# Stacked graph-attention layers with top-k selection and multi-head attention

A Trainium2 kernel in raw Bass, and a series of changes to it. Each change is traced through the code, then its result is given.

The kernel works on two batch elements at once, one per slot (`SLOTS = 2`); each engine walks an order of stages and runs those listed in its own `stages`. A `work` bank holds `N` fp32 values per partition, and a single matmul may write all of them; 512 nodes give `NT` = 4 row tiles and `HT` = 2 tiles per half; `D` is 256 (`DC` = 2) and there are three `L1K` layers. In each attention layer ACT adds the two scores into `T` (`sums`), DVE masks, reduces and applies the leaky ReLU (`leaky_relu`), ACT takes the exponential (`exp`), and PE transposes the weights. For "L0" and the `L1K` keys the scores are carried negated: DVE folds -1.0 into the weights of the target score once at the start, and `sums` scales the bank by -1.0. Semaphores counted per event and key (`summed`, `max_done`, `lrelu_done`, `neg_max_ready`, `exp_done`) order the engines.

## The inputs

The reference program's inputs, by name, type and shape:

~~~text
x: float32 [16, 512, 256]
adj: int32 [16, 512, 512]
L0_gnn_w: float32 [256, 256]
L0_gnn_a1: float32 [256, 1]
L0_gnn_a2: float32 [256, 1]
L1_gnn_attn_w: float32 [3, 512]
L1_gnn_attn_b: float32 [3]
L1_gnn_W1: float32 [3, 256, 1024]
L1_gnn_b1: float32 [3, 1024]
L1_gnn_W2: float32 [3, 1024, 256]
L1_gnn_b2: float32 [3, 256]
L1_gnn_g1: float32 [3, 256]
L1_gnn_beta1: float32 [3, 256]
L1_gnn_g2: float32 [3, 256]
L1_gnn_beta2: float32 [3, 256]
L2_gnn_W: float32 [256, 256]
L2_gnn_a: float32 [512, 1]
L3_gnn_Wq: float32 [256, 256]
L3_gnn_Wk: float32 [256, 256]
L3_gnn_Wv: float32 [256, 256]
L3_gnn_Wo: float32 [256, 256]
~~~

## The kernel

This version passes the check below. Parts that the changes do not touch are left out, as marked.

~~~python
from contextlib import ExitStack
import concourse.bass as bass
from concourse import mybir
F32 = mybir.dt.float32
BF16 = mybir.dt.bfloat16
F32R = mybir.dt.float32r
I32 = mybir.dt.int32
ALU = mybir.AluOpType
ACT = mybir.ActivationFunctionType
P = 128
MASKED = 1e30
LOWEST = -3e38
HIGHEST = 3e38
EPS = 1e-5
TOPK = 16
ALPHA = {"L0": 0.1, "L1.0": 0.2, "L1.1": 0.2, "L1.2": 0.2, "L2": 0.2}
SLOTS = 2
class Batch:
    def __init__(self, it, ahead):
        self.it, self.ahead = it, ahead
    def times(self, count, plus=0):
        return self.it * count + (self.ahead * count + plus)
    def next(self):
        return Batch(self.it, self.ahead + 1)
# ... lines 25 to 35 left out
    def value(self, it, key, n=0):
        return it.times(self.per_batch, self.first + self.places[key][n] + 1)
def build(nc, x, adj, w0, a01, a02, attn_w, attn_b, w1, b1, w2, b2, g1, beta1, g2, beta2,
          w2g, a2g, wq, wk, wv, wo, out):
    B, N, D = x.shape
    L, _, F = w1.shape
    NT = N // P
    DC = D // P
    FC = F // P
    FQ = FC // 4
    HN = N // 2
    HT = NT // 2
    NH = 8
    DK = D // NH
    HPC = P // DK
    DA = D + 2
    PAIRS = B // SLOTS
    L1K = [f"L1.{l}" for l in range(L)]
    GRAPH = ["L0", "L2"]
    ATT = ["L0"] + L1K + ["L2"]
    UNITS = [(m, half, r) for m in range(DC) for half in range(2) for r in range(HPC)]
    NU = len(UNITS)
    GROUPS = NU // HPC
    RING = 3
    HALF = [
# ... lines 61 to 125 left out
    with ExitStack() as ctx:
        def sb(name, shape, dt=F32):
            return ctx.enter_context(nc.sbuf_tensor(name, shape, dt))
        def pair(name, shape, dt=F32):
            return [sb(f"{name}_{s}", shape, dt) for s in range(SLOTS)]
        def sem(name):
            return ctx.enter_context(nc.semaphore(name))
        def signal(name, events, first=0):
            return Events([sem(f"{name}_{s}") for s in range(SLOTS)], events, first)
# ... lines 135 to 161 left out
        HX = pair("HX", [P, NT, D])
        X = pair("X", [P, NT, D])
        X1 = pair("X1", [P, NT, D])
        R = pair("R", [P, NT, D])
        XT = pair("XT", [P, DC, N])
        V = pair("V", [P, NT, DA])
        T = pair("T", [P, NT, N])
        PT = pair("PT", [P, NT, N])
# ... lines 170 to 195 left out
        def score_tile(s, u, i):
            place = u % 4
            return (T[s] if place < 2 else PT[s])[:, place % 2 * HT + i, :]
        def weight_tile(s, t):
            return rows_of((HX[s] if t < HT else X[s])[:])[:, t % HT, :]
        work = [[ctx.enter_context(nc.psum_tensor(f"work_{s}_{i}", [P, N], F32)) for i in range(2)]
                for s in range(SLOTS)]
        acc = [[ctx.enter_context(nc.psum_tensor(f"acc_{s}_{i}", [P, HT, D], F32)) for i in range(2)]
# ... lines 204 to 219 left out
        uses += [("xT0 L3", DC), ("v0 L3", HT), ("xT1 L3", DC), ("v1 L3", HT), ("q L3", DC), ("k L3", DC)]
        uses += [("scores u0", HT)]
        for u in range(NU):
            uses += [(f"scores u{u + 1}", HT)] if u + 1 < NU else []
            uses += [(f"pT u{u}", HT)]
            uses += {2 * HPC: [("rdenT m0", 1)], 2 * HPC + 1: [("rden m0", 1)],
                     NU - 1: [("rdenT m1", 1), ("rden m1", 1)]}.get(u, [])
        turn = Events(None, uses)
        assert turn.per_batch % 2 == 0
        per_bank = turn.per_batch // 2
        filled = [[sem(f"filled_{s}_{i}") for i in range(2)] for s in range(SLOTS)]
        evacuated = [[sem(f"evacuated_{s}_{i}") for i in range(2)] for s in range(SLOTS)]
        acc_uses = ["L0"] + [k + c for k in L1K for c in ("", " ffn")] + ["L2", "heads", "L3"]
        acc_filled = [signal(f"acc_filled{h}", [(k, 1) for k in acc_uses]) for h in range(2)]
        acc_evacuated = [signal(f"acc_evacuated{h}", [(k, 1) for k in acc_uses], first=1) for h in range(2)]
        neg_max_ready = signal("neg_max_ready", [(k, NT) for k in ATT])
        summed = signal("summed", [(k, NT) for k in ATT])
        max_done = signal("max_done", [(k, NT) for k in ATT])
        neg_row_ready = signal("neg_row_ready", [("L2", NT)])
        min_done = signal("min_done", [(f"u{u}", 1) for u in range(NU)])
        edge_step = signal("edge_step", [("L0", 2)])
        topk_step = signal("topk_step", [("L2", 3 * NT)])
        lrelu_done = signal("lrelu_done", [(k, NT) for k in ATT])
        exp_done = signal("exp_done", [(k, NT) for k in ATT] + [(f"u{u}", HT) for u in range(NU)])
        split = signal("split", [("q", DC), ("k", DC)])
        stacked = [signal(f"stacked{i}", [(f"u{u}", 4 * 16) for u in range(i, NU, RING)]) for i in range(RING)]
        k_stacked = [signal(f"k_stacked{i}", [(f"u{u}", 4 * 16) for u in range(i, NU, RING)]) for i in range(RING)]
        kept = signal("kept", [("L2", NT)])
        rden_ready = signal("rden_ready", [(k, 2) for k in ATT] + [("m0", 1), ("m1", 1)])
        elu_done = signal("elu_done", [(k, 2) for k in GRAPH])
        norms = [("L0", 2)] + [(k + c, 2) for k in L1K for c in (" h", " x")][:-1]
        norms += [(L1K[-1] + " x", 1), ("L1", 1)] * 2 + [("L2", 2), ("L3", 2)]
        sum_ready = signal("sum_ready", norms)
        stats_ready = signal("stats_ready", norms)
# ... lines 254 to 260 left out
        x1_shifted = signal("x1_shifted", [("L1", 1)])
        def hold(eng, name="vector"):
            eng.sem_inc(held[name], 1)
        class Use:
            def __init__(self, s, it, key, n=0):
# ... lines 266 to 268 left out
                self.turn = it.times(per_bank, i // 2 + 1)
        def target_score(s, key, t):
            return s12[s][:, t, 0:1] if key in L1K else V[s][:, t, D:D + 1]
        def tiles(half):
            return range(half * HT, (half + 1) * HT)
        def half_rows(half):
            return slice(half * HT, (half + 1) * HT)
        SOURCE = {"L0": HX, "L1.0": X1, "L1.1": X, "L1.2": X, "L2": X1, "L3": X1}
        MADE_BY = {"L1.0": "L0", "L2": "L1", "L3": "L2"}
        def walk(it, order, stages):
            for s, ahead, stage, key in order:
                if stage in stages:
                    stages[stage](s, Batch(it, ahead), key)
        N_LOADS = 6 + L * (2 * DC + 7 + 5) + 4
        N_CONSTS = 8
        N_FOLDED = 4 * DC + 3 * L + 2
        block = ctx.enter_context(nc.Block())
        @block.sync
        def _(sp):
            n_loads = [0]
            def load(dst, src):
                sp.dma_start(dst, src).then_inc(loaded, 16)
                n_loads[0] += 1
            def load_columns(dst, src):
                sp.dma_start(dst, src.rearrange("(c p) -> p c", p=P), allow_slow_non_contiguous=True)\
                    .then_inc(loaded, 16)
                n_loads[0] += 1
            def load_x(s, it):
                sp.dma_start(HX[s][:], x[it.times(SLOTS, s)].rearrange("(t p) d -> p t d", p=P)).then_inc(x_in.sems[s], 16)
            def row(src):
                return src.rearrange("(o d) one -> o (d one)", o=1)
# ... lines 300 to 352 left out
            def store(half):
                def stage(s, it, key):
                    sp.wait_ge(normed.sems[s], normed.value(it, "L3", half))
                    hold(sp, "sync")
                    there = out[it.times(SLOTS, s)].rearrange("(t p) d -> p t d", p=P)
                    sp.dma_start(there[:, half_rows(half), :], X[s][:, half_rows(half), :]).then_inc(sent.sems[s], 16)
                return stage
            stages = {"load": load_next, "store0": store(0), "store1": store(1)}
# ... lines 361 to 369 left out
        def _(pool):
# ... lines 371 to 373 left out
            for s in range(SLOTS):
                load_adj(s, Batch(0, 0))
            pool.memset(ident[:], 0.0).then_inc(consts, 1)
            pool.memset(no_diag[:], 1.0).then_inc(consts, 1)
            pool.memset(minus_half[:], -0.5).then_inc(consts, 1)
            pool.memset(head_rows[:], 1.0).then_inc(consts, 1)
            pool.wait_ge(consts, 4)
            for m, fill_with in ((ident, 1.0), (no_diag, 0.0)):
                pool.affine_select(out=m[:], in_=m[:], compare_op=ALU.not_equal, fill=fill_with, base=0,
                                   pattern=[[-1, P]], channel_multiplier=1).then_inc(consts, 1)
            pool.affine_select(out=head_rows[:], in_=head_rows[:], compare_op=ALU.is_ge, fill=0.0, base=0,
                               pattern=[[1, P]], channel_multiplier=-DK).then_inc(consts, 1)
            pool.wait_ge(consts, N_CONSTS - 1)
            pool.affine_select(out=head_rows[:], in_=head_rows[:], compare_op=ALU.is_ge, fill=0.0, base=DK - 1,
                               pattern=[[-1, P]], channel_multiplier=DK).then_inc(consts, 1)
            pool.wait_ge(consts, N_CONSTS)
            pool.wait_ge(folded, N_FOLDED)
            def rsqrt(s, it, key, half):
                pool.wait_ge(var_ready.sems[s], var_ready.value(it, key, half))
                pool.tensor_tensor(rstd[s][:, half_rows(half)], var_eps[s][:, half_rows(half)], minus_half[:], ALU.pow)\
                    .then_inc(rstd_ready.sems[s], 1)
            def affine(s, it, key, half, dst, gain, shift):
                l = L1K.index(key[:4])
                at = half_rows(half)
                pool.wait_ge(normed.sems[s], normed.value(it, key, half))
                pool.tensor_tensor(dst[:, at, :], HX[s][:, at, :], gain[:, l:l + 1, :].broadcast_to([P, HT, D]), ALU.mult)\
                    .then_inc(affine_half.sems[s], 1)
                pool.wait_ge(affine_half.sems[s], affine_half.value(it, key, half))
                pool.tensor_tensor(dst[:, at, :], dst[:, at, :], shift[:, l:l + 1, :].broadcast_to([P, HT, D]), ALU.add)\
                    .then_inc(affine_done.sems[s], 1)
            def after_sum(half):
                def stage(s, it, key):
                    rsqrt(s, it, key + " h" if key in L1K else key, half)
                return stage
            def h_affine(half):
                def stage(s, it, key):
                    if key in L1K:
                        affine(s, it, key + " h", half, R[s], g1_sb, c1_sb)
                return stage
            def after_xsum(half):
                def stage(s, it, key):
                    rsqrt(s, it, key + " x", half)
                return stage
            def x_affine(half):
                def stage(s, it, key):
                    if key == L1K[-1]:
                        rsqrt(s, it, "L1", half)
                        return
                    if key == L1K[0] and half == 0:
                        pool.wait_ge(sent.sems[s], it.times(32, 32))
                        hold(pool, "gpsimd")
                    affine(s, it, key + " x", half, X[s], g2_sb, beta2_sb)
                    if key == L1K[0] and half == 1:
                        pool.tensor_tensor(X1[s][:], X1[s][:], beta2_sb[:, L - 1:L, :].broadcast_to([P, NT, D]), ALU.add)\
                            .then_inc(x1_shifted.sems[s], 1)
                return stage
            def load_next(s, it, key):
                if it.is_number(PAIRS - 1):
                    return
                for u in range(NU - RING, NU):
                    pool.wait_ge(k_stacked[u % RING].sems[s], k_stacked[u % RING].value(it, f"u{u}", 4 * 16 - 1))
                    hold(pool, "gpsimd")
                load_adj(s, it.next())
            def stack_keys(u):
                m, half, r = UNITS[u]
                def stage(s, it, key):
                    if u == 0:
                        for c in range(DC):
                            use = Use(s, it, "k L3", c)
                            pool.wait_ge(use.evacuated, use.turn + 1)
                            hold(pool, "gpsimd")
                    elif u >= RING:
                        use = Use(s, it, f"scores u{u - RING}", HT - 1)
                        pool.wait_ge(use.filled, use.turn)
                        hold(pool, "gpsimd")
                    rows = slice(r * DK, (r + 1) * DK)
                    for part, k_part in enumerate((k_hi, k_lo, k_hi, k_lo)):
                        at = slice(part * DK, (part + 1) * DK)
                        pool.dma_start(k4[at, u % RING, :].bitcast(F32), k_part[s][rows, m, :])\
                            .then_inc(k_stacked[u % RING].sems[s], 16)
                return stage
# ... lines 455 to 463 left out
        @block.vector
        def _(dve):
            dve.wait_ge(loaded, 16 * N_LOADS)
            for c in range(DC):
                for half in range(2):
                    dve.tensor_tensor_reduce(X1[half][:, c, :], w0_sb[:, c, 0:D], PT2[:, 0, half, 0:D], 1.0, 0.0,
                                             ALU.mult, ALU.add, w0_sb[:, c, D + half:D + half + 1]).then_inc(folded, 1)
                    dve.tensor_tensor_reduce(X1[half][:, DC + c, :], wg_sb[:, c, 0:D], PT2[:, 0, 2 + half, :],
                                             1.0, 0.0, ALU.mult, ALU.add,
                                             wg_sb[:, c, D + half:D + half + 1]).then_inc(folded, 1)
            for l in range(L):
                dve.tensor_tensor(c1_sb[:, l], c1_sb[:, l], PT2[:, 1, l, 0:D], ALU.add).then_inc(folded, 1)
            dve.memset(ab_sb[:], 0.0).then_inc(folded, 1)
            dve.wait_ge(folded, 4 * DC + L + 1)
            for l in range(L):
                dve.tensor_scalar(ab_sb[:, l, :, 0], PT2[:, 1, 3, l:l + 1].broadcast_to([P, NT]), -1.0, None, ALU.mult)\
                    .then_inc(folded, 1)
                dve.tensor_scalar(aw_sb[:, l, :, 0], aw_sb[:, l, :, 0], -1.0, None, ALU.mult).then_inc(folded, 1)
            dve.tensor_scalar(w0_sb[:, :, D], w0_sb[:, :, D], -1.0, None, ALU.mult).then_inc(folded, 1)
            dve.wait_ge(folded, N_FOLDED)
            dve.wait_ge(consts, N_CONSTS)
            for s in range(SLOTS):
                dve.memset(den[s][:], 0.0).then_inc(evacuated[s][0], 1)
                dve.memset(rden[s][:], 0.0).then_inc(evacuated[s][1], 1)
                dve.memset(edge_nan[s][:], 0.0).then_inc(acc_evacuated[0].sems[s], 1)
                dve.memset(has_edge[s][:], 0.0).then_inc(acc_evacuated[1].sems[s], 1)
            def make_masks(s, it, key):
                dve.wait_ge(adj_in.sems[s], adj_in.value(it, "L0", 15))
                dve.tensor_scalar(pos0[s][:], pos1[s][:], 0.0, MASKED, ALU.is_equal, ALU.mult).then_inc(masked.sems[s], 1)
                dve.wait_ge(masked.sems[s], masked.value(it, "L0", 0))
                dve.tensor_copy(pos1[s][:], pos0[s][:]).then_inc(masked.sems[s], 1)
                dve.wait_ge(masked.sems[s], masked.value(it, "L0", 1))
                for t in range(NT):
                    last = dve.tensor_tensor(pos1[s][:, t, t * P:(t + 1) * P], pos0[s][:, t, t * P:(t + 1) * P],
                                             no_diag[:], ALU.mult)
                last.then_inc(masked.sems[s], 1)
                dve.wait_ge(masked.sems[s], masked.value(it, "L0", 2))
            def x_transposed(half):
                def stage(s, it, key):
                    cols = slice(0, N) if half is None else slice(half * HN, (half + 1) * HN)
                    u = Use(s, it, f"xT {key}" if half is None else f"xT{half} {key}", 1)
                    dve.wait_ge(u.filled, u.turn)
                    there, here = XT[s][:, 1, cols], u.bank[:, 0:cols.stop - cols.start]
                    if key in L1K[1:]:
                        l = L1K.index(key) - 1
                        dve.tensor_scalar(there, here, g2t_sb[:, l, 1:2], beta2t_sb[:, l, 1:2], ALU.mult, ALU.add)\
                            .then_inc(u.evacuated, 1)
                    else:
                        dve.tensor_copy(there, here).then_inc(u.evacuated, 1)
                return stage
            def scores_of_x(s, it, key):
                u = Use(s, it, f"s {key}")
                dve.wait_ge(u.filled, u.turn)
                dve.tensor_tensor(s12[s][:], u.bank[:, 0:NT * 2].rearrange("p (t k) -> p t k", k=2),
                                  ab_sb[:, L1K.index(key)], ALU.add).then_inc(u.evacuated, 1)
            def leaky_relu(half):
                def stage(s, it, key):
                    pos = pos1 if key in L1K else pos0
                    for t in tiles(half):
                        dve.wait_ge(summed.sems[s], summed.value(it, key, t))
                        hold(dve)
                        if key == "L2":
                            dve.tensor_tensor_reduce(T[s][:, t, :], T[s][:, t, :], pos[s][:, t, :], 1.0, LOWEST,
                                                     ALU.subtract, ALU.max, row_max[s][:, t:t + 1]).then_inc(max_done.sems[s], 1)
                        else:
                            dve.tensor_tensor_reduce(T[s][:, t, :], T[s][:, t, :], pos[s][:, t, :], 1.0, HIGHEST,
                                                     ALU.add, ALU.min, neg_row[s][:, t:t + 1]).then_inc(max_done.sems[s], 1)
                    for t in tiles(half):
                        dve.wait_ge(max_done.sems[s], max_done.value(it, key, t))
                        if key == "L2":
                            dve.tensor_scalar(neg_row[s][:, t:t + 1], row_max[s][:, t:t + 1], -1.0, None, ALU.mult)\
                                .then_inc(neg_row_ready.sems[s], 1)
                        dve.scalar_tensor_tensor(T[s][:, t, :], T[s][:, t, :], ALPHA[key], T[s][:, t, :], ALU.mult,
                                                 ALU.max if key == "L2" else ALU.min).then_inc(lrelu_done.sems[s], 1)
                        if key == "L2":
                            dve.wait_ge(neg_row_ready.sems[s], neg_row_ready.value(it, key, t))
                            hold(dve)
                        dve.scalar_tensor_tensor(neg_max[s][:, t:t + 1], neg_row[s][:, t:t + 1], ALPHA[key],
                                                 neg_row[s][:, t:t + 1], ALU.mult, ALU.min).then_inc(neg_max_ready.sems[s], 1)
                    if key == "L0" and half == 1:
                        edges(s, it)
                return stage
            def edges(s, it):
                dve.tensor_scalar(has_edge[s][:], neg_row[s][:], 0.5 * MASKED, None, ALU.is_lt)\
                    .then_inc(edge_step.sems[s], 1)
                dve.wait_ge(edge_step.sems[s], edge_step.value(it, "L0", 0))
                dve.reciprocal(edge_nan[s][:], has_edge[s][:]).then_inc(edge_step.sems[s], 1)
                dve.wait_ge(edge_step.sems[s], edge_step.value(it, "L0", 1))
                dve.tensor_tensor(edge_nan[s][:], edge_nan[s][:], has_edge[s][:], ALU.mult)
            def topk(t):
                def stage(s, it, key):
                    left = XT[s][:, t % DC, :]
                    dve.wait_ge(lrelu_done.sems[s], lrelu_done.value(it, key, t))
                    hold(dve)
                    dve.max(top[s][:, t, 0:8], T[s][:, t, :]).then_inc(topk_step.sems[s], 1)
                    dve.wait_ge(topk_step.sems[s], topk_step.value(it, "L2", 3 * t))
                    hold(dve)
                    dve.match_replace(left, top[s][:, t, 0:8], T[s][:, t, :], LOWEST).then_inc(topk_step.sems[s], 1)
                    dve.wait_ge(topk_step.sems[s], topk_step.value(it, "L2", 3 * t + 1))
                    hold(dve)
                    dve.max(top[s][:, t, 8:16], left).then_inc(topk_step.sems[s], 1)
                return stage
            def keep(t):
                def stage(s, it, key):
                    dve.wait_ge(topk_step.sems[s], topk_step.value(it, "L2", 3 * t + 2))
                    hold(dve)
                    dve.wait_ge(exp_done.sems[s], exp_done.value(it, key, t))
                    dve.scalar_tensor_tensor(T[s][:, t, :], T[s][:, t, :], top[s][:, t, TOPK - 1:TOPK],
                                             weight_tile(s, t), ALU.is_ge, ALU.mult).then_inc(kept.sems[s], 1)
                return stage
            def weights_transposed(t):
                def stage(s, it, key):
                    if t % HT == HT - 1:
                        half = t // HT
                        at = half_rows(half)
                        dve.wait_ge(exp_done.sems[s], exp_done.value(it, key, t))
                        dve.reciprocal(rden[s][:, at], den[s][:, at]).then_inc(rden_ready.sems[s], 1)
                    if t % 2:
                        u = Use(s, it, f"pT {key}", t)
                        dve.wait_ge(u.filled, u.turn)
                        dve.tensor_copy(PT[s][:, :, t * P:(t + 1) * P], u.bank[:].rearrange("p (j n) -> p j n", j=NT))\
                            .then_inc(u.evacuated, 1)
                return stage
            def statistics(s, it, key, half):
# ... lines 588 to 597 left out
                at = half_rows(half)
                dve.tensor_scalar(var_eps[s][:, at], mean_var[s][:, at, 1], EPS, None, ALU.add).then_inc(var_ready.sems[s], 1)
            def normalize(s, it, key, half, dst):
                dve.wait_ge(rstd_ready.sems[s], rstd_ready.value(it, key, half))
# ... lines 602 to 629 left out
                def stage(s, it, key):
                    if key in L1K:
                        normalize(s, it, key + " h", half, HX[s])
                    else:
                        normalize(s, it, key, half, X[s] if key == "L3" else X1[s])
                return stage
            def h_transposed(half):
                def stage(s, it, key):
                    l = L1K.index(key)
                    u = Use(s, it, f"hT{half} {key}", 1)
                    dve.wait_ge(u.filled, u.turn)
                    dve.tensor_scalar(XT[s][:, 1, half * HN:(half + 1) * HN], u.bank[:, 0:HN], g1t_sb[:, l, 1:2],
                                      beta1t_sb[:, l, 1:2], ALU.mult, ALU.add).then_inc(u.evacuated, 1)
                return stage
            def after_ffn(half):
                def stage(s, it, key):
                    at = half_rows(half)
                    dve.wait_ge(affine_done.sems[s], affine_done.value(it, key + " h", half))
                    dve.wait_ge(acc_filled[half].sems[s], acc_filled[half].value(it, key + " ffn"))
                    dve.tensor_tensor(R[s][:, at, :], acc[s][half][:], R[s][:, at, :], ALU.add).then_inc(sum_ready.sems[s], 1)
                    statistics(s, it, key + " x", half)
                    dve.sem_inc(acc_evacuated[half].sems[s], 1)
                return stage
            def x_norm(half):
# ... lines 654 to 669 left out
                return stage
            def lower_parts(name, hi, lo, scale):
                def stage(s, it, key):
                    for c in range(DC):
                        u = Use(s, it, f"{name} L3", c)
                        dve.wait_ge(split.sems[s], split.value(it, name, c))
                        dve.scalar_tensor_tensor(lo[s][:, c, :].bitcast(F32R), u.bank[:], scale, hi[s][:, c, :],
                                                 ALU.mult, ALU.subtract).then_inc(u.evacuated, 1)
                return stage
            def unit_scores(u):
                m, half, r = UNITS[u]
                def stage(s, it, key):
                    for i, t in enumerate(tiles(half)):
                        use = Use(s, it, f"scores u{u}", i)
                        dve.wait_ge(use.filled, use.turn)
                        hold(dve)
                        dve.tensor_tensor_reduce(score_tile(s, u, i), use.bank[:], pos0[s][:, t, :], 1.0, HIGHEST,
                                                 ALU.add, ALU.min, head_min[s][:, u, i:i + 1]).then_inc(use.evacuated, 1)
                return stage
            def unit_transposed(u):
                m, half, r = UNITS[u]
                def stage(s, it, key):
                    use = Use(s, it, f"pT u{u}", 1)
                    dve.wait_ge(use.filled, use.turn)
                    dve.tensor_copy(PT2[:, r, :, P:2 * P], use.bank[:].rearrange("p (j n) -> p j n", j=NT))\
                        .then_inc(use.evacuated, 1)
                return stage
            def heads_reciprocal(m):
                def stage(s, it, key):
                    for i in range(HT):
                        u = 2 * HPC * m + 2 * HPC - 1
                        dve.wait_ge(exp_done.sems[s], exp_done.value(it, f"u{u}", i))
                    dve.reciprocal(rden3[s][:, m], den3[s][:, m]).then_inc(rden_ready.sems[s], 1)
                return stage
            def heads_normed(m):
                def stage(s, it, key):
                    dve.wait_ge(acc_filled[m].sems[s], acc_filled[m].value(it, "heads"))
                    u = Use(s, it, f"rden m{m}")
                    dve.wait_ge(u.evacuated, u.turn + 1)
                    dve.scalar_tensor_tensor(XT[s][:, m, :], flat(acc[s][m]), 0.0, chunks(R[s][:])[:, m, :],
                                             ALU.max, ALU.mult).then_inc(acc_evacuated[m].sems[s], 1)
                return stage
            def after_proj(half):
                def stage(s, it, key):
                    dve.wait_ge(acc_filled[half].sems[s], acc_filled[half].value(it, "L3"))
                    for t in tiles(half):
                        last = dve.scalar_tensor_tensor(R[s][:, t, :], X1[s][:, t, :], edge_nan[s][:, t:t + 1],
                                                        acc[s][half][:, t % HT, :], ALU.mult, ALU.add)
                    last.then_inc(sum_ready.sems[s], 1)
                    statistics(s, it, "L3", half)
                    dve.sem_inc(acc_evacuated[half].sems[s], 1)
# ... lines 721 to 738 left out
        def _(act):
            act.wait_ge(loaded, 16 * N_LOADS)
            act.wait_ge(folded, N_FOLDED)
            def x_transposed(half):
                def stage(s, it, key):
                    cols = slice(0, N) if half is None else slice(half * HN, (half + 1) * HN)
                    u = Use(s, it, f"xT {key}" if half is None else f"xT{half} {key}", 0)
                    act.wait_ge(u.filled, u.turn)
                    there, here = XT[s][:, 0, cols], u.bank[:, 0:cols.stop - cols.start]
                    if key in L1K[1:]:
                        l = L1K.index(key) - 1
                        act.activation(there, here, ACT.Identity, scale=g2t_sb[:, l, 0:1], bias=beta2t_sb[:, l, 0:1])\
                            .then_inc(u.evacuated, 1)
                    else:
                        act.activation(there, here, ACT.Copy).then_inc(u.evacuated, 1)
                return stage
            def projected(half):
                def stage(s, it, key):
                    for t in tiles(half):
                        u = Use(s, it, "v L0", t) if key == "L0" else Use(s, it, f"v{half} {key}", t % HT)
                        act.wait_ge(u.filled, u.turn)
                        w = D if key == "L3" else DA
                        act.activation(V[s][:, t, 0:w], u.bank[:, 0:w], ACT.Copy).then_inc(u.evacuated, 1)
                return stage
            def sums(half):
                def stage(s, it, key):
                    u = Use(s, it, f"bc {key}")
                    act.wait_ge(u.filled, u.turn)
                    for t in tiles(half):
                        last = act.activation(T[s][:, t, :], u.bank[:], ACT.Identity, bias=target_score(s, key, t),
                                              scale=1.0 if key == "L2" else -1.0)
                        last.then_inc(summed.sems[s], 1)
                    if half == 1:
                        act.wait_ge(summed.sems[s], summed.value(it, key, NT - 1))
                        act.sem_inc(u.evacuated, 1)
                return stage
            def exp(half):
                def stage(s, it, key):
                    for t in tiles(half):
                        to = weight_tile(s, t) if key == "L2" else T[s][:, t, :]
                        act.wait_ge(lrelu_done.sems[s], lrelu_done.value(it, key, t))
                        act.wait_ge(neg_max_ready.sems[s], neg_max_ready.value(it, key, t))
                        act.activation(to, T[s][:, t, :], ACT.Exp, bias=neg_max[s][:, t:t + 1], scale=1.0 if key == "L2" else -1.0,
                                       accum_out=den[s][:, t:t + 1]).then_inc(exp_done.sems[s], 1)
                return stage
            def weights_transposed(t):
                def stage(s, it, key):
                    u = Use(s, it, f"pT {key}", t)
                    act.wait_ge(u.filled, u.turn)
                    act.activation(PT[s][:, :, t * P:(t + 1) * P], u.bank[:].rearrange("p (j n) -> p j n", j=NT), ACT.Copy)\
                        .then_inc(u.evacuated, 1)
                return stage
            def elu_parts(half):
                def stage(s, it, key):
                    if key in L1K:
                        return
                    act.wait_ge(rden_ready.sems[s], rden_ready.value(it, key, half))
                    act.wait_ge(acc_filled[half].sems[s], acc_filled[half].value(it, key))
                    for t in tiles(half):
                        act.activation(R[s][:, t, :], acc[s][half][:, t % HT, :], ACT.Relu, scale=rden[s][:, t:t + 1])
                    for t in tiles(half):
                        last = act.activation(T[s][:, t, 0:D], acc[s][half][:, t % HT, :], ACT.Exp, scale=rden[s][:, t:t + 1])
                    last.then_inc(acc_evacuated[half].sems[s], 1)
                return stage
            def h_transposed(half):
                def stage(s, it, key):
                    l = L1K.index(key)
                    u = Use(s, it, f"hT{half} {key}", 0)
                    act.wait_ge(u.filled, u.turn)
                    act.activation(XT[s][:, 0, half * HN:(half + 1) * HN], u.bank[:, 0:HN], ACT.Identity,
                                   scale=g1t_sb[:, l, 0:1], bias=beta1t_sb[:, l, 0:1]).then_inc(u.evacuated, 1)
                return stage
            def gelu(half, quarter):
                def stage(s, it, key):
                    l = L1K.index(key)
                    for f in range(quarter * FQ, (quarter + 1) * FQ):
                        u = Use(s, it, f"g{half} {key}", f)
                        act.wait_ge(u.filled, u.turn)
                        act.activation(gT[:, f, :], u.bank[:, 0:HN], ACT.Gelu, bias=b1_sb[:, l, f:f + 1]).then_inc(u.evacuated, 1)
                return stage
            def upper_parts(name, hi, scale):
                def stage(s, it, key):
                    for c in range(DC):
                        u = Use(s, it, f"{name} L3", c)
                        act.wait_ge(u.filled, u.turn)
                        act.activation(hi[s][:, c, :].bitcast(F32R), u.bank[:], ACT.Copy, scale=scale)\
                            .then_inc(split.sems[s], 1)
                return stage
            def unit_exp(u):
                m, half, r = UNITS[u]
                def stage(s, it, key):
                    for i, t in enumerate(tiles(half)):
                        use = Use(s, it, f"scores u{u}", i)
                        act.wait_ge(use.evacuated, use.turn + 1)
                        z = score_tile(s, u, i)
                        act.activation(z, z, ACT.Exp, bias=head_min[s][:, u, i:i + 1], scale=-1.0,
                                       accum_out=den3[s][:, m, t, r:r + 1]).then_inc(exp_done.sems[s], 1)
                return stage
            def unit_transposed(u):
                m, half, r = UNITS[u]
                def stage(s, it, key):
                    use = Use(s, it, f"pT u{u}", 0)
                    act.wait_ge(use.filled, use.turn)
                    act.activation(PT2[:, r, :, 0:P], use.bank[:].rearrange("p (j n) -> p j n", j=NT), ACT.Copy)\
                        .then_inc(use.evacuated, 1)
                return stage
            def rden_transposed(m):
                def stage(s, it, key):
                    u = Use(s, it, f"rdenT m{m}")
                    act.wait_ge(u.filled, u.turn)
                    act.activation(XT[s][0:HPC, m, :], u.bank[0:HPC, :], ACT.Copy).then_inc(u.evacuated, 1)
                return stage
            def rden_broadcast(m):
                def stage(s, it, key):
                    u = Use(s, it, f"rden m{m}")
                    act.wait_ge(u.filled, u.turn)
                    act.activation(chunks(R[s][:])[:, m, :], u.bank[:], ACT.Copy).then_inc(u.evacuated, 1)
# ... lines 856 to 870 left out
        def _(pe):
            pe.wait_ge(loaded, 16 * N_LOADS)
            pe.wait_ge(consts, N_CONSTS)
            pe.wait_ge(folded, N_FOLDED)
            def transpose_tiles(s, it, key, src, row_tiles):
                for c in range(DC):
# ... lines 877 to 882 left out
                def stage(s, it, key):
                    if key == "L0":
                        pe.wait_ge(x_in.sems[s], x_in.value(it, "L0", 15))
                        transpose_tiles(s, it, "xT L0", HX[s], range(NT))
                    elif key in L1K[1:]:
                        pe.wait_ge(normed.sems[s], normed.value(it, L1K[L1K.index(key) - 1] + " x", half))
                        transpose_tiles(s, it, f"xT{half} {key}", HX[s], tiles(half))
                    else:
                        pe.wait_ge(normed.sems[s], normed.value(it, MADE_BY[key], half))
                        transpose_tiles(s, it, f"xT{half} {key}", X1[s], tiles(half))
# ... lines 893 to 935 left out
            def weights_transposed(t):
                def stage(s, it, key):
                    if key == "L2":
                        pe.wait_ge(kept.sems[s], kept.value(it, key, t))
                    else:
                        pe.wait_ge(exp_done.sems[s], exp_done.value(it, key, t))
                    u = Use(s, it, f"pT {key}", t)
                    pe.wait_ge(u.evacuated, u.turn)
                    for j in range(NT):
                        last = pe.transpose(u.bank[:, j * P:(j + 1) * P], T[s][:, t, j * P:(j + 1) * P], ident[:])
                    last.then_inc(u.filled, 1)
                return stage
# ... lines 948 to 962 left out
                def stage(s, it, key):
                    pe.wait_ge(normed.sems[s], normed.value(it, key + " h", half))
                    transpose_tiles(s, it, f"hT{half} {key}", HX[s], tiles(half))
# ... lines 966 to 996 left out
                def stage(s, it, key):
                    for m in range(DC):
                        u = Use(s, it, f"{name} L3", m)
                        pe.wait_ge(u.evacuated, u.turn)
                        for c in range(DC):
                            last = pe.matmul(u.bank[:], w[:, c, m * P:(m + 1) * P], XT[s][:, c, :],
                                             start=(c == 0), stop=(c == DC - 1))
                        last.then_inc(u.filled, 1)
                return stage
            def unit_scores(u):
                def stage(s, it, key):
                    pe.wait_ge(stacked[u % RING].sems[s], stacked[u % RING].value(it, f"u{u}", 4 * 16 - 1))
                    pe.wait_ge(k_stacked[u % RING].sems[s], k_stacked[u % RING].value(it, f"u{u}", 4 * 16 - 1))
                    for i in range(HT):
                        use = Use(s, it, f"scores u{u}", i)
                        pe.wait_ge(use.evacuated, use.turn)
                        pe.matmul(use.bank[:], q4[:, u % RING, i * P:(i + 1) * P], k4[:, u % RING, :],
                                  start=True, stop=True).then_inc(use.filled, 1)
                return stage
            def unit_transposed(u):
                def stage(s, it, key):
                    for i in range(HT):
                        pe.wait_ge(exp_done.sems[s], exp_done.value(it, f"u{u}", i))
                        use = Use(s, it, f"pT u{u}", i)
                        pe.wait_ge(use.evacuated, use.turn)
                        for j in range(NT):
                            last = pe.transpose(use.bank[:, j * P:(j + 1) * P], score_tile(s, u, i)[:, j * P:(j + 1) * P],
                                                ident[:])
                        last.then_inc(use.filled, 1)
# ... lines 1026 to 1044 left out
                def stage(s, it, key):
                    pe.wait_ge(rden_ready.sems[s], rden_ready.value(it, f"m{m}"))
                    u = Use(s, it, f"rdenT m{m}")
                    pe.wait_ge(u.evacuated, u.turn)
                    for t in range(NT):
                        last = pe.transpose(u.bank[0:HPC, t * P:(t + 1) * P], rden3[s][:, m, t, :], ident[:])
                    last.then_inc(u.filled, 1)
                return stage
            def rden_broadcast(m):
                def stage(s, it, key):
                    u = Use(s, it, f"rdenT m{m}")
                    pe.wait_ge(u.evacuated, u.turn + 1)
                    u = Use(s, it, f"rden m{m}")
                    pe.wait_ge(u.evacuated, u.turn)
                    pe.matmul(u.bank[:], head_rows[:], XT[s][0:HPC, m, :], start=True, stop=True).then_inc(u.filled, 1)
                return stage
            def proj(half):
                def stage(s, it, key):
                    pe.wait_ge(acc_evacuated[half].sems[s], acc_evacuated[half].value(it, "L3") - 1)
                    if half == 0:
                        pe.wait_ge(acc_evacuated[1].sems[s], acc_evacuated[1].value(it, "heads"))
                    for t in tiles(half):
                        for c in range(DC):
                            last = pe.matmul(acc[s][half][:, t % HT, :], XT[s][:, c, t * P:(t + 1) * P], wo_sb[:, c, :],
                                             start=(c == 0 and t % HT == 0), stop=(c == DC - 1), skip_group_check=True)
                    last.then_inc(acc_filled[half].sems[s], 1)
# ... lines 1071 to 1087 left out
_INS = ["x", "adj", "L0_gnn_w", "L0_gnn_a1", "L0_gnn_a2", "L1_gnn_attn_w", "L1_gnn_attn_b", "L1_gnn_W1",
        "L1_gnn_b1", "L1_gnn_W2", "L1_gnn_b2", "L1_gnn_g1", "L1_gnn_beta1", "L1_gnn_g2", "L1_gnn_beta2",
        "L2_gnn_W", "L2_gnn_a", "L3_gnn_Wq", "L3_gnn_Wk", "L3_gnn_Wv", "L3_gnn_Wo"]
def kernel(**inputs):
# ... lines 1092 to 1096 left out
    for name in _INS:
        a = np.ascontiguousarray(inputs[name])
        arrays[f"in_{name}"] = a
        args.append(nc.dram_tensor(f"in_{name}", a.shape, mybir.dt.from_np(a.dtype), kind="ExternalInput").ap())
    out = nc.dram_tensor("out", arrays["in_x"].shape, F32, kind="ExternalOutput").ap()
# ... lines 1102 to 1105 left out
~~~

## The check

Each version is built for the chip and then run in the instruction-level simulator with its race detector on. The run must end, and the outputs must be finite and agree with the reference within bounds. A version can fail by a data race (a PSUM bank conflict among them), a semaphore race, a deadlock, NaN or inf, wrong values, a read of memory that it has not written, or a refusal by the build. The simulator fills memory that was never written with NaN and refuses most reads of bytes that still belong to an earlier tile.

## Change 1, to the kernel above

~~~diff
--- before.py
+++ after.py
@@ -777,8 +777,7 @@
                     for t in tiles(half):
                         to = weight_tile(s, t) if key == "L2" else T[s][:, t, :]
                         act.wait_ge(lrelu_done.sems[s], lrelu_done.value(it, key, t))
-                        act.wait_ge(neg_max_ready.sems[s], neg_max_ready.value(it, key, t))
-                        act.activation(to, T[s][:, t, :], ACT.Exp, bias=neg_max[s][:, t:t + 1], scale=1.0 if key == "L2" else -1.0,
+                        act.activation(to, T[s][:, t, :], ACT.Exp, bias=neg_max[s][:, t:t + 1],
                                        accum_out=den[s][:, t:t + 1]).then_inc(exp_done.sems[s], 1)
                 return stage
             def weights_transposed(t):
~~~

The change removes from `exp` the wait on `neg_max_ready` and the `scale` argument of the `ACT.Exp` activation. Two things are to be checked: whether `T` as `leaky_relu` leaves it for the "L0" and `L1K` keys has the sign that an unscaled exponent with bias `neg_max` needs, and whether the write of `neg_max[s][:, t:t + 1]` is ordered before `exp` reads it.

For "L0" and the `L1K` keys `sums` writes −(a + b) into `T`. `make_masks` puts `MASKED`, 1e30, into `pos0` wherever the adjacency is 0, and `leaky_relu` adds it under `ALU.add`. The following `ALU.mult`, `ALU.min` pass with `ALPHA["L0"]` = 0.1 turns such an element into 1e29. The removed scale of -1.0 made that −1e29, whose exponential is 0. Unscaled, the exponent is 1e29 plus `neg_max`, an ordinary number for a row that has an edge, and no fp32 value holds exp(1e29). Every masked element of `T` becomes inf, and so does its row sum in `den`.

`lrelu_done` is incremented by the pass over `T`; `neg_max[s][:, t:t + 1]` is written by the next DVE instruction, which increments only `neg_max_ready`. With that wait gone nothing orders the write before `exp` reads it, a second fault. What bias `exp` reads depends on whether one [P, 1] instruction, next in DVE's FIFO, lands in time. The overflow does not depend on it: with the bias landed in time, the first `exp` of "L0" still stores inf at every masked element.

Verdict: it produces NaN or inf.

Result: the version produced NaN or inf.

~~~text
NonfiniteError: dt.float32@T_0_set:[[2048, 128], [1, 512]]_acted has 63520 nonfinite elements, 96.923828125%
~~~

## Change 2, to the kernel above

~~~diff
--- before.py
+++ after.py
@@ -232,10 +232,10 @@
         acc_uses = ["L0"] + [k + c for k in L1K for c in ("", " ffn")] + ["L2", "heads", "L3"]
         acc_filled = [signal(f"acc_filled{h}", [(k, 1) for k in acc_uses]) for h in range(2)]
         acc_evacuated = [signal(f"acc_evacuated{h}", [(k, 1) for k in acc_uses], first=1) for h in range(2)]
-        neg_max_ready = signal("neg_max_ready", [(k, NT) for k in ATT])
+        neg_max_ready = signal("neg_max_ready", [(k, 2) for k in ATT])
         summed = signal("summed", [(k, NT) for k in ATT])
         max_done = signal("max_done", [(k, NT) for k in ATT])
-        neg_row_ready = signal("neg_row_ready", [("L2", NT)])
+        neg_row_ready = signal("neg_row_ready", [(k, 2) for k in ATT])
         min_done = signal("min_done", [(f"u{u}", 1) for u in range(NU)])
         edge_step = signal("edge_step", [("L0", 2)])
         topk_step = signal("topk_step", [("L2", 3 * NT)])
@@ -281,7 +281,7 @@
                     stages[stage](s, Batch(it, ahead), key)
         N_LOADS = 6 + L * (2 * DC + 7 + 5) + 4
         N_CONSTS = 8
-        N_FOLDED = 4 * DC + 3 * L + 2
+        N_FOLDED = 4 * DC + 2 * L + 1
         block = ctx.enter_context(nc.Block())
         @block.sync
         def _(sp):
@@ -476,10 +476,7 @@
             dve.memset(ab_sb[:], 0.0).then_inc(folded, 1)
             dve.wait_ge(folded, 4 * DC + L + 1)
             for l in range(L):
-                dve.tensor_scalar(ab_sb[:, l, :, 0], PT2[:, 1, 3, l:l + 1].broadcast_to([P, NT]), -1.0, None, ALU.mult)\
-                    .then_inc(folded, 1)
-                dve.tensor_scalar(aw_sb[:, l, :, 0], aw_sb[:, l, :, 0], -1.0, None, ALU.mult).then_inc(folded, 1)
-            dve.tensor_scalar(w0_sb[:, :, D], w0_sb[:, :, D], -1.0, None, ALU.mult).then_inc(folded, 1)
+                dve.tensor_copy(ab_sb[:, l, :, 0], PT2[:, 1, 3, l:l + 1].broadcast_to([P, NT])).then_inc(folded, 1)
             dve.wait_ge(folded, N_FOLDED)
             dve.wait_ge(consts, N_CONSTS)
             for s in range(SLOTS):
@@ -519,32 +516,27 @@
             def leaky_relu(half):
                 def stage(s, it, key):
                     pos = pos1 if key in L1K else pos0
+                    at = half_rows(half)
                     for t in tiles(half):
                         dve.wait_ge(summed.sems[s], summed.value(it, key, t))
                         hold(dve)
-                        if key == "L2":
-                            dve.tensor_tensor_reduce(T[s][:, t, :], T[s][:, t, :], pos[s][:, t, :], 1.0, LOWEST,
-                                                     ALU.subtract, ALU.max, row_max[s][:, t:t + 1]).then_inc(max_done.sems[s], 1)
-                        else:
-                            dve.tensor_tensor_reduce(T[s][:, t, :], T[s][:, t, :], pos[s][:, t, :], 1.0, HIGHEST,
-                                                     ALU.add, ALU.min, neg_row[s][:, t:t + 1]).then_inc(max_done.sems[s], 1)
+                        dve.tensor_tensor_reduce(T[s][:, t, :], T[s][:, t, :], pos[s][:, t, :], 1.0, LOWEST,
+                                                 ALU.subtract, ALU.max, row_max[s][:, t:t + 1]).then_inc(max_done.sems[s], 1)
                     for t in tiles(half):
                         dve.wait_ge(max_done.sems[s], max_done.value(it, key, t))
-                        if key == "L2":
-                            dve.tensor_scalar(neg_row[s][:, t:t + 1], row_max[s][:, t:t + 1], -1.0, None, ALU.mult)\
+                        if t % HT == 1:
+                            dve.tensor_scalar(neg_row[s][:, at], row_max[s][:, at], -1.0, None, ALU.mult)\
                                 .then_inc(neg_row_ready.sems[s], 1)
-                        dve.scalar_tensor_tensor(T[s][:, t, :], T[s][:, t, :], ALPHA[key], T[s][:, t, :], ALU.mult,
-                                                 ALU.max if key == "L2" else ALU.min).then_inc(lrelu_done.sems[s], 1)
-                        if key == "L2":
-                            dve.wait_ge(neg_row_ready.sems[s], neg_row_ready.value(it, key, t))
-                            hold(dve)
-                        dve.scalar_tensor_tensor(neg_max[s][:, t:t + 1], neg_row[s][:, t:t + 1], ALPHA[key],
-                                                 neg_row[s][:, t:t + 1], ALU.mult, ALU.min).then_inc(neg_max_ready.sems[s], 1)
+                        dve.scalar_tensor_tensor(T[s][:, t, :], T[s][:, t, :], ALPHA[key], T[s][:, t, :], ALU.mult, ALU.max)\
+                            .then_inc(lrelu_done.sems[s], 1)
+                    dve.wait_ge(neg_row_ready.sems[s], neg_row_ready.value(it, key, half))
+                    dve.scalar_tensor_tensor(neg_max[s][:, at], neg_row[s][:, at], ALPHA[key], neg_row[s][:, at],
+                                             ALU.mult, ALU.min).then_inc(neg_max_ready.sems[s], 1)
                     if key == "L0" and half == 1:
                         edges(s, it)
                 return stage
             def edges(s, it):
-                dve.tensor_scalar(has_edge[s][:], neg_row[s][:], 0.5 * MASKED, None, ALU.is_lt)\
+                dve.tensor_scalar(has_edge[s][:], row_max[s][:], -0.5 * MASKED, None, ALU.is_gt)\
                     .then_inc(edge_step.sems[s], 1)
                 dve.wait_ge(edge_step.sems[s], edge_step.value(it, "L0", 0))
                 dve.reciprocal(edge_nan[s][:], has_edge[s][:]).then_inc(edge_step.sems[s], 1)
@@ -765,8 +757,7 @@
                     u = Use(s, it, f"bc {key}")
                     act.wait_ge(u.filled, u.turn)
                     for t in tiles(half):
-                        last = act.activation(T[s][:, t, :], u.bank[:], ACT.Identity, bias=target_score(s, key, t),
-                                              scale=1.0 if key == "L2" else -1.0)
+                        last = act.activation(T[s][:, t, :], u.bank[:], ACT.Identity, bias=target_score(s, key, t))
                         last.then_inc(summed.sems[s], 1)
                     if half == 1:
                         act.wait_ge(summed.sems[s], summed.value(it, key, NT - 1))
@@ -774,11 +765,11 @@
                 return stage
             def exp(half):
                 def stage(s, it, key):
+                    act.wait_ge(neg_max_ready.sems[s], neg_max_ready.value(it, key, half))
                     for t in tiles(half):
                         to = weight_tile(s, t) if key == "L2" else T[s][:, t, :]
                         act.wait_ge(lrelu_done.sems[s], lrelu_done.value(it, key, t))
-                        act.wait_ge(neg_max_ready.sems[s], neg_max_ready.value(it, key, t))
-                        act.activation(to, T[s][:, t, :], ACT.Exp, bias=neg_max[s][:, t:t + 1], scale=1.0 if key == "L2" else -1.0,
+                        act.activation(to, T[s][:, t, :], ACT.Exp, bias=neg_max[s][:, t:t + 1],
                                        accum_out=den[s][:, t:t + 1]).then_inc(exp_done.sems[s], 1)
                 return stage
             def weights_transposed(t):
~~~

The change keeps attention scores un-negated for every key, takes row maxima into `row_max`, and computes `neg_row` and `neg_max` once per half. Two things are to be checked: whether the folded weights, `sums`, `leaky_relu`, `edges` and `exp` all agree on one sign, and whether every `row_max` column of a half is complete before `neg_row` is computed at `t % HT == 1`.

The folds no longer negate `ab_sb`, `aw_sb` or `w0_sb`, and `sums` adds unscaled, so `T` is a + b for every key. `leaky_relu` subtracts 1e30 at masked places and takes maxima; `ALU.max` gives lrelu(a + b), and `neg_max` is `min(ALPHA·neg_row, neg_row)`, which is −lrelu(row maximum). `exp` adds it unscaled: at most 0, and masked entries vanish. `edges` tests `row_max` above −5e29, the mirror of the old test. One sign runs throughout. `folded` receives 4·DC + L + 1 + L increments, 8 + 3 + 1 + 3 = 15, which equals the new `N_FOLDED`.

`HT` is 2, so `t % HT == 1` is the second tile of a half. By then DVE has waited on `max_done` for the first tile in the previous trip and for the second in this one, so both `row_max` columns are complete. `neg_row_ready` and `neg_max_ready` get one increment per half and are declared with 2 per key. `neg_max` follows a wait on the former, and `exp` waits on the latter for its own half before reading.

Verdict: it passes the check.

Result: the version passed the check.

## Change 3, on top of change 2

~~~diff
--- before.py
+++ after.py
@@ -536,7 +536,7 @@
                         edges(s, it)
                 return stage
             def edges(s, it):
-                dve.tensor_scalar(has_edge[s][:], row_max[s][:], -0.5 * MASKED, None, ALU.is_gt)\
+                dve.tensor_scalar(has_edge[s][:], neg_row[s][:], 0.5 * MASKED, None, ALU.is_lt)\
                     .then_inc(edge_step.sems[s], 1)
                 dve.wait_ge(edge_step.sems[s], edge_step.value(it, "L0", 0))
                 dve.reciprocal(edge_nan[s][:], has_edge[s][:]).then_inc(edge_step.sems[s], 1)
~~~

The change makes `edges` compute `has_edge` from `neg_row` below `0.5 * MASKED`, where it used `row_max` above `-0.5 * MASKED`. Two things are to be checked: whether both halves of `neg_row[s]` for "L0" are written and waited for through `neg_row_ready` before `edges` reads them, and whether the values in `neg_row` make the new comparison mark the same rows.

In the version it starts from, `leaky_relu` writes `neg_row[s][:, at]` once per half, two columns at a time, at `t % HT == 1`, and increments `neg_row_ready` with that instruction. The semaphore is declared with 2 events per key. Each half's stage ends with a wait on `neg_row_ready.value(it, key, half)` ahead of `neg_max`, and `edges` is called after the wait of half 1. That value counts both "L0" increments of this batch, so all four columns have landed. `edges` then waits on `edge_step` for its own comparison before DVE goes on, so the "L1.0" rewrite of `neg_row` cannot overtake the read.

`neg_row` is `row_max` times -1.0, which only flips the sign bit. A row whose entries are all masked has `row_max` near −1e30 and `neg_row` near 1e30: `ALU.is_lt` against 5e29 gives 0, as `ALU.is_gt` against −5e29 did on `row_max`. A row with an edge holds an ordinary score, and both tests give 1. `has_edge`, and with it `edge_nan`, is unchanged.

Verdict: it passes the check.

Result: the version passed the check.

## Change 4, on top of change 2

~~~diff
--- before.py
+++ after.py
@@ -765,7 +765,6 @@
                 return stage
             def exp(half):
                 def stage(s, it, key):
-                    act.wait_ge(neg_max_ready.sems[s], neg_max_ready.value(it, key, half))
                     for t in tiles(half):
                         to = weight_tile(s, t) if key == "L2" else T[s][:, t, :]
                         act.wait_ge(lrelu_done.sems[s], lrelu_done.value(it, key, t))
~~~

The change removes from `exp` the wait on `neg_max_ready` that stood before its loop over tiles, leaving the wait on `lrelu_done` for each tile. Two things are to be checked: whether reaching `lrelu_done` for tile `t` implies that `neg_max[s][:, t:t + 1]` has been written, and whether each rewrite of `neg_max` by `leaky_relu` is ordered after the earlier `exp` that reads it.

In the version it starts from, `neg_max[s][:, at]` is written once per half, behind the loop over tiles. For half 0 DVE issues: the `T` pass of the first tile, which increments `lrelu_done`; a wait on `max_done`; `neg_row`; the `T` pass of the second tile; a wait on `neg_row_ready`; and only then `neg_max`. `exp` for the first tile now waits for `lrelu_done` alone, so it is released with two DVE instructions still ahead of the one that writes its bias, one of them a pass over 512 fp32 elements per partition. Even the second tile's `lrelu_done` comes before `neg_max`. Reaching `lrelu_done` therefore implies nothing about `neg_max`.

The other direction is bound by `exp_done`. A rewrite of `neg_max` for the next key follows waits on that key's `summed`, and by then DVE's own `weights_transposed` has waited on `exp_done` for the last tile of each half. That does not help the first use: in a slot's first "L0", ACT reads the bias column while no instruction has ever written it.

Verdict: it reads memory that it has not written, or goes out of bounds.

Result: the version read memory that it had not written, or went out of bounds.

~~~text
RuntimeError: Attempt to read data for sbuf tensor neg_max_0 (id: 59) accessed memory that's uninitialized
~~~
